# A change to a kernel

A Trainium2 kernel in raw Bass. Each change is traced through the code before it is run; then its result is given, and at the end why.

## The inputs

From the reference program:

~~~python
kernel_name = 'mk_seq_preln_d2_jaxref_r8_31c526'
~~~

The reference program's inputs, by name, type and shape:

~~~text
L0_attn_x: float32 [2, 1024, 128]
L0_attn_Wq: float32 [128, 128]
L0_attn_bq: float32 [128]
L0_attn_Wk: float32 [128, 128]
L0_attn_bk: float32 [128]
L0_attn_Wv: float32 [128, 128]
L0_attn_bv: float32 [128]
L0_attn_Wo: float32 [128, 128]
L0_attn_bo: float32 [128]
L0_ffn_w_gate: float32 [352, 128]
L0_ffn_w_up: float32 [352, 128]
L0_ffn_w_down: float32 [128, 352]
L1_attn_log_A: float32 [128, 32]
L1_attn_B_w: float32 [32, 128]
L1_attn_B_b: float32 [32]
L1_attn_C_w: float32 [32, 128]
L1_attn_C_b: float32 [32]
L1_attn_D_skip: float32 [128]
L1_attn_dt_w: float32 [128, 128]
L1_attn_dt_b: float32 [128]
L1_ffn_gate_w: float32 [128, 8]
L1_ffn_w1: float32 [8, 128, 512]
L1_ffn_b1: float32 [8, 512]
L1_ffn_w2: float32 [8, 512, 128]
L1_ffn_b2: float32 [8, 128]
~~~

## The kernel

This version passes the check below. Parts that the changes do not touch are left out, as marked.

~~~python
from contextlib import ExitStack
import numpy as np
import concourse.bass as bass
from concourse import mybir
F32 = mybir.dt.float32
BF16 = mybir.dt.bfloat16
F32R = mybir.dt.float32r
ALU = mybir.AluOpType
ACT = mybir.ActivationFunctionType
AX = mybir.AxisListType
P = 128
BATCH = 2
SEQ = 1024
TOKENS = BATCH * SEQ
D = 128
TILES = TOKENS // P
BANK = 512
CHUNKS = TOKENS // BANK
EPS = 1e-5
HEADS = 16
HD = D // HEADS
QUAD = 4
PASSES = BATCH * HEADS // QUAD
QC = QUAD * HD
KT = SEQ // P
PARTS = 3
PROD = PARTS * PARTS * HD
ROWS = 96
ATT_SCALE = 1.0 / float(np.sqrt(np.float32(HD)))
VW = 16
STEPS = 2 * KT
MAX_TILES = 2
SETS = 3
MIDS = [0.25, 0.75, 1.25, 1.75, 2.5, 3.5, 5.0]
HELPED = 3
JUMPS = [0.5, 0.5, 0.5, 0.5, 1.0, 1.0, 2.0]
FFN = 352
PEEL = 8
RING = 4
QB = 16
NSTATE = 32
EXPERTS = 8
HIDDEN = 512
HT = HIDDEN // P
UNITS = 2 * CHUNKS
WF = 6 * D + FFN
QMAX = 4 * FFN
def build_kernel(nc, i, out):
    ctx = ExitStack()
    def sb(name, shape, dt=F32):
        return ctx.enter_context(nc.sbuf_tensor(name, shape, dt))
    def sem(name):
        return ctx.enter_context(nc.semaphore(name))
    with ctx:
        ps = ctx.enter_context(nc.psum_tensor("ps", [P, 8, BANK], F32))
        x = sb("x", [P, TILES, D])
        xc = sb("xc", [P, TILES, D])
        sq = sb("sq", [P, TILES, D])
        xt = sb("xt", [P, TOKENS])
        ident = sb("ident", [P, P])
        stat = sb("stat", [P, 4, TILES])
        zero = sb("zero", [P, 2])
        borders = sb("borders", [P, 2])
        expo = sb("expo", [P, TILES])
        wf = sb("wf", [P, WF])
        wfq = sb("wfq", [P, WF])
        wgu_t = sb("wgu_t", [P, 2, FFN])
# ... lines 68 to 82 left out
        def sb(name, shape, dt=F32):
            return phase.enter_context(nc.sbuf_tensor(name, shape, dt))
# ... lines 85 to 107 left out
        rden = sb("rden", [P, BATCH, SEQ])
        num = sb("num", [P, TOKENS])
        phase.close()
        fa = sb("fa", [P, 2, QMAX])
        fx = sb("fx", [P, 2, QMAX])
        fs = sb("fs", [P, 2, QMAX], BF16)
        fg = sb("fg", [P, 4, QMAX], BF16)
        fg_high = sb("fg_high", [P, 2, 3, QMAX], BF16)
        fblk = sb("fblk", [P, 2, 3, QMAX // QB])
        silu = sb("silu", [P, 2, FFN])
        hid = sb("hid", [P, 2, 4 * FFN])
        hid_q = sb("hid_q", [P, 2, 4 * FFN])
        hid_t = sb("hid_t", [P, 3, BANK])
        phase.close()
        dbx = sb("dbx", [P, RING, SEQ])
        hst = sb("hst", [P, RING, SEQ])
        cbr = sb("cbr", [P, RING, SEQ])
# ... lines 125 to 153 left out
        q_dram = nc.dram_tensor("q_dram", (PASSES, 2, PARTS, QC, BANK), BF16, kind="Internal").ap()
        k_dram = nc.dram_tensor("k_dram", (PASSES, 2, PARTS, QC, BANK), BF16, kind="Internal").ap()
        o_dram = nc.dram_tensor("o_dram", (PASSES, P, SEQ), F32, kind="Internal").ap()
        c_dram = nc.dram_tensor("c_dram", (EXPERTS, TOKENS), F32, kind="Internal").ap()
        s_dram = nc.dram_tensor("s_dram", (BATCH, NSTATE, SEQ), F32, kind="Internal").ap()
        r_dram = nc.dram_tensor("r_dram", (BATCH, HEADS, SEQ), F32, kind="Internal").ap()
# ... lines 160 to 165 left out
        s_normed = sem("s_normed")
        s_turned = sem("s_turned")
        s_xt = sem("s_xt")
# ... lines 169 to 184 left out
        s_qk = [sem(f"s_qk{n}") for n in range(SETS)]
# ... lines 186 to 200 left out
        s_y = sem("s_y")
        s_res = sem("s_res")
        s_out = sem("s_out")
        s_wf = sem("s_wf")
        s_wfz = sem("s_wfz")
        s_high_act = sem("s_high_act")
        s_high_pool = sem("s_high_pool")
        s_border = sem("s_border")
        s_blk = sem("s_blk")
        s_ss = sem("s_ss")
        s_qx = sem("s_qx")
        s_qa = sem("s_qa")
        s_quant = sem("s_quant")
        s_wft_ps = sem("s_wft_ps")
        s_wft = sem("s_wft")
        s_gu = sem("s_gu")
        s_silu = sem("s_silu")
        s_hid = sem("s_hid")
        s_ht_ps = sem("s_ht_ps")
# ... lines 220 to 274 left out
        count = {"dve": 0, "pool": 0}
        def dve_step(ins):
            count["dve"] += 1
            ins.then_inc(s_v1, 1)
            nc.vector.wait_ge(s_v1, count["dve"])
        def pool_step(ins):
            count["pool"] += 1
            ins.then_inc(s_p1, 1)
            nc.gpsimd.wait_ge(s_p1, count["pool"])
        def bc(ap2, n):
            return ap2.unsqueeze(2).to_broadcast([ap2.shape[0], ap2.shape[1], n])
        def abar(slot):
            return ps[:, 2 + 2 * (slot % 2):4 + 2 * (slot % 2), :].rearrange("p k t -> p (k t)")
        def norm_dve_a(k, h):
            a, b = h * TILES // 2, (h + 1) * TILES // 2
            dve_step(nc.vector.tensor_reduce(stat[:, 0, a:b], x[:, a:b, :], AX.X, ALU.add))
            dve_step(nc.vector.tensor_scalar(stat[:, 1, a:b], stat[:, 0, a:b], 1.0 / D, None, ALU.mult))
            if k:
                nc.vector.wait_ge(s_turned, 4 * k)
            nc.vector.tensor_tensor(xc[:, a:b, :], x[:, a:b, :], bc(stat[:, 1, a:b], D),
                                    ALU.subtract).then_inc(s_centred, 1)
        def norm_dve_var(k, h):
            a, b = h * TILES // 2, (h + 1) * TILES // 2
            nc.vector.wait_ge(s_squared, 2 * k + h + 1)
            nc.vector.tensor_reduce(stat[:, 2, a:b], sq[:, a:b, :], AX.X, ALU.add).then_inc(s_var, 1)
        def norm_dve_scale(k, h):
            a, b = h * TILES // 2, (h + 1) * TILES // 2
            u = 2 * k + h
            nc.vector.wait_ge(s_rstd, u + 1)
            nc.vector.wait_ge(s_centred, u + 1)
            nc.vector.tensor_tensor(xc[:, a:b, :], xc[:, a:b, :], bc(stat[:, 3, a:b], D),
                                    ALU.mult).then_inc(s_normed, 1)
        def norm_dve_b(k, h):
            norm_dve_var(k, h)
            norm_dve_scale(k, h)
        def norm_act(k, h):
            a, b = h * TILES // 2, (h + 1) * TILES // 2
            u = 2 * k + h
            nc.scalar.wait_ge(s_centred, u + 1)
            if k:
                nc.scalar.wait_ge(s_var, u - 1)
            if k == 2:
                nc.scalar.wait_ge(s_turned, 8)
            nc.scalar.activation(sq[:, a:b, :], xc[:, a:b, :], ACT.Square).then_inc(s_squared, 1)
        def norm_pool(k, h):
            a, b = h * TILES // 2, (h + 1) * TILES // 2
            u = 2 * k + h
            nc.gpsimd.wait_ge(s_var, u + 1)
            if k:
                nc.gpsimd.wait_ge(s_normed, u - 1)
            pool_step(nc.gpsimd.tensor_scalar(stat[:, 3, a:b], stat[:, 2, a:b], 1.0 / D, EPS, ALU.mult, ALU.add))
            nc.gpsimd.tensor_tensor(stat[:, 3, a:b], stat[:, 3, a:b], expo[:, a:b], ALU.pow).then_inc(s_rstd, 1)
        def turn_pe(k, g, bank=None):
            bank = g if bank is None else bank
            nc.tensor.wait_ge(s_normed, 2 * k + g // 2 + 1)
            if k:
                nc.tensor.wait_ge(s_xt, 4 * (k - 1) + g + 1)
            for j in range(4):
                mm = nc.tensor.transpose(ps[:, bank, j * P:(j + 1) * P], xc[:, 4 * g + j, :], ident[:])
            mm.then_inc(s_turned, 1)
        def turn_act(k, g, bank=None):
            bank = g if bank is None else bank
            nc.scalar.wait_ge(s_turned, 4 * k + g + 1)
            if k == 2:
                nc.scalar.wait_ge(s_gu, TILES)
            if k == 3:
                nc.scalar.wait_ge(s_skip, BATCH)
            nc.scalar.activation(xt[:, g * BANK:(g + 1) * BANK], ps[:, bank, :], ACT.Copy).then_inc(s_xt, 1)
        X_PIECE = (1, 3)
        HID_PIECE = (2, 4, 5, 6)
        def blocks(ap):
            return ap.rearrange("p (b k) -> p b k", k=QB)
        def x_half(t, h):
            return t[:, 8 * h:8 * h + 8, :].rearrange("p t c -> p (t c)")
        def quant_scale(n, src, ready=None):
            w = src.shape[1]
            blk = fblk[:, n % 2, :, 0:w // QB]
            if ready:
                nc.vector.wait_ge(*ready)
            if n >= 2:
                nc.vector.wait_ge(s_quant, n - 1)
            dve_step(nc.vector.tensor_reduce(blk[:, 0], blocks(src), AX.X, ALU.max, apply_absolute_value=True))
            dve_step(nc.vector.tensor_scalar(blk[:, 1], blk[:, 0], 1.0 / 6.0, 1e-12, ALU.mult, ALU.max))
            nc.vector.reciprocal(blk[:, 2], blk[:, 1]).then_inc(s_blk, 1)
        def quant_pool(n, src):
            w = src.shape[1]
            nc.gpsimd.wait_ge(s_blk, n + 1)
            if n >= 2:
                nc.gpsimd.wait_ge(s_quant, n - 1)
            nc.gpsimd.tensor_tensor(blocks(fx[:, n % 2, 0:w]), blocks(src), bc(fblk[:, n % 2, 2, 0:w // QB], QB),
                                    ALU.mult).then_inc(s_qx, 1)
            nc.gpsimd.wait_ge(s_qa, 2 * (n + 1))
            if n >= HELPED:
                nc.gpsimd.wait_ge(s_qx, n + 1)
                nc.gpsimd.tensor_scalar(fg_high[:, n % 2, 0, 0:w], fa[:, n % 2, 0:w], MIDS[4], JUMPS[4], ALU.is_gt,
                                        ALU.mult).then_inc(s_high_pool, 1)
                nc.gpsimd.wait_ge(s_high_pool, n - HELPED + 1)
            nc.gpsimd.tensor_tensor(blocks(fx[:, n % 2, 0:w]), blocks(fs[:, n % 2, 0:w]),
                                    bc(fblk[:, n % 2, 1, 0:w // QB], QB), ALU.mult).then_inc(s_ss, 1)
        def quant_act(n, w):
            nc.scalar.wait_ge(s_qx, n + 1)
            if n >= 2:
                nc.scalar.wait_ge(s_quant, n - 1)
                nc.scalar.wait_ge(s_ss, n - 1)
            nc.scalar.activation(fa[:, n % 2, 0:w], fx[:, n % 2, 0:w], ACT.Abs).then_inc(s_qa, 1)
            nc.scalar.activation(fs[:, n % 2, 0:w], fx[:, n % 2, 0:w], ACT.Sign).then_inc(s_qa, 1)
        def borders_act(n, w):
            nc.scalar.wait_ge(s_qa, 2 * (n + 1))
            for m in range(2):
                high = fg_high[:, n % 2, 1 + m, 0:w]
                nc.scalar.activation(high, fa[:, n % 2, 0:w], ACT.Sign, bias=borders[:, m:m + 1]).then_inc(s_border, 1)
                nc.scalar.wait_ge(s_border, 2 * (n - HELPED) + m + 1)
                nc.scalar.activation(high, high, ACT.Relu, scale=JUMPS[5 + m]).then_inc(s_high_act, 1)
        def quant_grid(n, dst, free=None, between=None, before_last=None):
            w = dst.shape[1]
            a = fa[:, n % 2, 0:w]
            g = [fg[:, m, 0:w] for m in range(4)] + [fg_high[:, n % 2, m, 0:w] for m in range(3)]
            nc.vector.wait_ge(s_qa, 2 * (n + 1))
            if n:
                nc.vector.wait_ge(s_quant, n)
            for m in range(7 if n < HELPED else 4):
                ins = nc.vector.tensor_scalar(g[m], a, MIDS[m], JUMPS[m], ALU.is_gt, ALU.mult)
            dve_step(ins)
            if between:
                between()
            if n >= HELPED:
                nc.vector.wait_ge(s_high_act, 2 * (n - HELPED + 1))
            for m in (0, 2, 5):
                ins = nc.vector.tensor_tensor(g[m], g[m], g[m + 1], ALU.add)
            dve_step(ins)
            dve_step(nc.vector.tensor_tensor(g[0], g[0], g[2], ALU.add))
            dve_step(nc.vector.tensor_tensor(g[0], g[0], g[5], ALU.add))
            if n >= HELPED:
                nc.vector.wait_ge(s_high_pool, n - HELPED + 1)
            dve_step(nc.vector.tensor_tensor(g[0], g[0], g[4], ALU.add))
            if before_last:
                before_last()
            if free:
                nc.vector.wait_ge(*free)
            nc.vector.wait_ge(s_ss, n + 1)
            nc.vector.tensor_tensor(dst, g[0], fx[:, n % 2, 0:w], ALU.mult).then_inc(s_quant, 1)
        N_CONST = 6 + 4 + 2
        N_W34 = 3 + 16 + 6
        LOADS = 16 * (2 * (PARTS + 1) + 1)
# ... lines 419 to 480 left out
            def store_out(it, half):
                sp.wait_ge(s_o, 2 * it + half + 2)
                sp.dma_start(o_dram[bass.ds(it, 1), :, half * BANK:(half + 1) * BANK].rearrange("o r t -> (o r) t"),
                             o_sb[:, half, :]).then_inc(s_o_out[half], 16)
# ... lines 485 to 497 left out
            def one_pass(it, p, more, again=None):
                if more:
                    store_maxima(it + 1, (p + 1) % SETS, 0)
                store_out(it, 0)
                if again is not None:
                    sp.wait_ge(s_pv, STEPS * (it + 1))
                    load(again, p)
                store_out(it, 1)
                if more:
                    store_maxima(it + 1, (p + 1) % SETS, 1)
# ... lines 508 to 526 left out
            def load_expert(e, p):
                sp.dma_start(w12[p][:, 0], i["L1_ffn_w1"][bass.ds(e, 1)].rearrange("o c h -> c (o h)")).then_inc(s_w12[p], 16)
                sp.dma_start(w12[p][:, 1].rearrange("p (t c) -> p t c", c=D),
                             i["L1_ffn_w2"][bass.ds(e, 1)].rearrange("o (t p) c -> p (o t) c", p=P)).then_inc(s_w12[p], 16)
            def load_gate(e, p):
                sp.dma_start(gate[:, p], c_dram[bass.ds(e, 1)].to_broadcast([P, TOKENS])).then_inc(s_gate[p], 16)
# ... lines 533 to 535 left out
            def load_c(b, n, slot):
                m = NSTATE * b + n
                if not (isinstance(m, int) and m < RING):
                    sp.wait_ge(s_hc, m - RING + 1)
                sp.dma_start(cbr[:, slot], s_dram[b, bass.ds(n, 1)].to_broadcast([P, SEQ])).then_inc(s_c[slot], 16)
# ... lines 541 to 567 left out
        @block.gpsimd
        def _(pool):
            nc.gpsimd.memset(zero[:], 0.0)
            for n in range(2):
                nc.gpsimd.memset(borders[:, n:n + 1], -MIDS[5 + n])
            nc.gpsimd.memset(fill[:, 0], 0.0)
            nc.gpsimd.memset(fill[:, 1], 1.0).then_inc(s_fill, 1)
            pool_step(nc.gpsimd.memset(expo[:], -0.5))
            for h in range(2):
                norm_pool(0, h)
            pool.wait_ge(s_rstd, 2)
            for n in range(SETS):
                ins = nc.gpsimd.memset(vq[n][:], 1.0)
            pool_step(ins)
            def third_part(u):
                b = u % 2
                pool.wait_ge(s_rest, u + 1)
                pool.wait_ge(s_part2, u + 1)
                nc.gpsimd.tensor_tensor(parts[:, u % CHUNKS, 2], rest[:, b], parts[:, u % CHUNKS, 1], ALU.subtract).then_inc(s_part3, 1)
            for u in range(2 * CHUNKS):
                b = u % 2
                pool.wait_ge(s_part1, u + 1)
                if u >= 2:
                    pool.wait_ge(s_part3, u - 1)
                nc.gpsimd.tensor_tensor(rest[:, b], rot[:, b, 2], parts[:, u % CHUNKS, 0], ALU.subtract).then_inc(s_rest, 1)
                if u:
                    third_part(u - 1)
            third_part(2 * CHUNKS - 1)
            def values(it, p):
                nc.gpsimd.tensor_copy(vq[p][:, :, :, 0:HD], v[:, bass.ds(it, 1)].rearrange(
                    "p o k (h d) -> p (o k) h d", d=HD)).then_inc(s_vq, 1)
            pool.wait_ge(s_v, 4)
            for p in range(SETS):
                values(p, p)
            with pool.Fori(1, PASSES // SETS) as r:
                for p in range(SETS):
                    pool.wait_ge(s_pv, STEPS * (SETS * (r - 1) + p + 1))
                    values(SETS * r + p, p)
            for p in range(PASSES % SETS):
                pool.wait_ge(s_pv, STEPS * (SETS * (PASSES // SETS - 1) + p + 1))
                values(PASSES - PASSES % SETS + p, p)
            hidden_slot = lambda g: hid[:, g % 2]
            norm_pool(1, 0)
            pool.wait_ge(s_qk[SETS - 1], LOADS * (PASSES // SETS + 1))
            quant_pool(0, wf[:])
            quant_pool(1, x_half(xc, 0))
            quant_pool(2, hidden_slot(0))
            norm_pool(1, 1)
            quant_pool(3, x_half(xc, 1))
            for g in range(1, 4):
                quant_pool(HID_PIECE[g], hidden_slot(g))
            norm_pool(2, 0)
            norm_pool(2, 1)
            def outflow(b, n, slot, turn):
                m = NSTATE * b + n
                pool.wait_ge(s_scan, m + 1)
                pool.wait_ge(s_c[slot], 16 * (NSTATE // RING * b + turn + 1))
                if not (isinstance(m, int) and m < RING):
                    pool.wait_ge(s_y3, m - RING + 1)
                nc.gpsimd.tensor_tensor(hc[:, slot], hst[:, slot], cbr[:, slot], ALU.mult).then_inc(s_hc, 1)
            for b in range(BATCH):
                if b == 0:
# ... lines 630 to 634 left out
            def split_weights(e, p):
                pool.wait_ge(s_w12[p], 16 * (e + 2 - p))
                nc.gpsimd.tensor_tensor(w12_h[:, p], w12[p], zero[:].unsqueeze(2).to_broadcast([P, 2, HIDDEN]),
                                        ALU.subtract).then_inc(s_w_h, 1)
                pool.wait_ge(s_w_h, e + 1)
                nc.gpsimd.tensor_tensor(w12_l[:, p], w12[p], w12_h[:, p].bitcast(F32), ALU.subtract).then_inc(s_w_l, 1)
# ... lines 641 to 652 left out
        def _(act):
# ... lines 654 to 659 left out
            def second_part(u):
                act.wait_ge(s_rest, u + 1)
                nc.scalar.activation(parts[:, u % CHUNKS, 1], rest[:, u % 2], ACT.Copy).then_inc(s_part2, 1)
# ... lines 663 to 676 left out
            def one_pass(it, first, between={}):
                for s in range(STEPS):
                    if s in between:
                        between[s]()
                    for j in range(4):
                        n = 4 * s + j
                        if j == 0 and s >= 2:
                            act.wait_ge(s_pv, STEPS * it + s - 1)
                        act.wait_ge(s_st, 4 * STEPS * it + n + 1)
                        nc.scalar.activation(prob[:, n % 8], ps[:, 4 + (first + n) % 3], ACT.Exp,
                                             scale=ATT_SCALE).then_inc(s_exp, 1)
                    if s == KT:
                        evacuate(it, 0)
                evacuate(it, 1)
            def evacuate(it, half):
                act.wait_ge(s_pv, STEPS * it + KT * (half + 1))
                act.wait_ge(s_o_out[half], 16 * (it + 1))
                nc.scalar.activation(o_sb[:, half], ps[:, 7], ACT.Copy).then_inc(s_o, 1)
# ... lines 695 to 699 left out
            one_pass(PASSES - 2, 0)
            def turned_weights():
                act.wait_ge(s_wft_ps, 1)
                nc.scalar.activation(wgu_t[:], ps[:, 1:3, 0:FFN], ACT.Copy).then_inc(s_wft, 1)
                nc.scalar.activation(wd_t[:, 0:2], ps[:, 3, 0:2 * D].rearrange("p (t c) -> p t c", c=D), ACT.Copy).then_inc(s_wft, 1)
                nc.scalar.activation(wd_t[0:FFN - 2 * P, 2], ps[0:FFN - 2 * P, 3, 2 * D:3 * D], ACT.Copy).then_inc(s_wft, 1)
            def turned_x(g, bank):
                act.wait_ge(s_turned, 4 + g + 1)
                act.wait_ge(s_v_ps, 4)
                nc.scalar.activation(xt[:, g * BANK:(g + 1) * BANK], ps[:, bank, :], ACT.Copy).then_inc(s_xt, 1)
            def turned_hidden(g):
                for j in range(3):
                    rows = min(P, FFN - j * P)
                    act.wait_ge(s_ht_ps, 3 * g + j + 1)
                    if g:
                        act.wait_ge(s_down, g)
                    nc.scalar.activation(hid_t[0:rows, j], ps[0:rows, 4 + j], ACT.Copy).then_inc(s_ht, 1)
            def silus(t0, t1):
                for t in range(t0, t1):
                    act.wait_ge(s_gu, t + 1)
                    if t >= 2:
                        act.wait_ge(s_hid, t - 1)
                    nc.scalar.activation(silu[:, t % 2], ps[:, 2 * (t % 2), 0:FFN], ACT.Silu).then_inc(s_silu, 1)
            one_pass(PASSES - 1, 4 * STEPS, {
                4: lambda: norm_act(1, 0),
                7: lambda: quant_act(0, WF),
                10: lambda: quant_act(1, TOKENS // 2),
                13: turned_weights})
            turned_x(0, 0)
            turned_x(1, 1)
            silus(0, 4)
            quant_act(2, QMAX)
            norm_act(1, 1)
            silus(4, 8)
            quant_act(3, TOKENS // 2)
            borders_act(3, TOKENS // 2)
            turned_hidden(0)
            quant_act(4, QMAX)
            borders_act(4, QMAX)
            turned_x(2, 4)
            turned_x(3, 5)
            silus(8, 16)
            quant_act(5, QMAX)
            borders_act(5, QMAX)
            turned_hidden(1)
            quant_act(6, QMAX)
            borders_act(6, QMAX)
            norm_act(2, 0)
            turned_hidden(2)
            act.wait_ge(s_dtw_ps, 1)
            nc.scalar.activation(ssm_t[:], ps[:, 0, 0:3 * D].rearrange("p (t c) -> p t c", c=D), ACT.Copy).then_inc(s_dtw, 1)
            nc.scalar.activation(b1t[:, 0:EXPERTS * HT], ps[:, 0, 3 * D:3 * D + EXPERTS * HT], ACT.Copy).then_inc(s_dtw, 1)
            nc.scalar.activation(sel_b[:], sel[:], ACT.Copy).then_inc(s_selb, 1)
            turn_act(2, 0)
            turn_act(2, 1)
            turned_hidden(3)
            def z_projected(c):
                w = slice(c * BANK, (c + 1) * BANK)
                act.wait_ge(s_zps, 3 * c + 1)
                nc.scalar.activation(zt[:, w], ps[:, 3], ACT.Identity, bias=cols[:, 0:1]).then_inc(s_z, 1)
            def softplus_exp(b):
                w = slice(b * SEQ, (b + 1) * SEQ)
                act.wait_ge(s_z, 2 * (b + 1))
                nc.scalar.activation(dt[:, w], zt[:, w], ACT.Abs).then_inc(s_e, 1)
                act.wait_ge(s_e, 2 * b + 1)
                nc.scalar.activation(dt[:, w], dt[:, w], ACT.Exp, scale=-1.0).then_inc(s_e, 1)
            def first_parts(b):
                w = slice(b * SEQ, (b + 1) * SEQ)
                act.wait_ge(s_bc, 4 * (b + 1))
                nc.scalar.activation(bcp[:, w], bc32[:, 0, w], ACT.Copy).then_inc(s_bp, 1)
# ... lines 770 to 775 left out
            def second_parts(b):
                w = slice(b * SEQ, (b + 1) * SEQ)
                act.wait_ge(s_rest3, b + 1)
                nc.scalar.activation(bcp[64:P, w], bc32[64:P, 0, w], ACT.Copy).then_inc(s_bp2, 1)
# ... lines 780 to 810 left out
            def turn_and_round(g):
                turn_act(3, g)
                nc.scalar.activation(xh[:, g * BANK:(g + 1) * BANK], ps[:, g], ACT.Copy).then_inc(s_xh, 1)
# ... lines 814 to 854 left out
        def _(dve):
# ... lines 856 to 903 left out
            with dve.Fori(1, PASSES - 1) as it:
                maxima(it)
            def inverse_denominators(b):
                dve.wait_ge(s_od[b], 16)
                nc.vector.reciprocal(den[:, b], den[:, b]).then_inc(s_rden, 1)
            def attention_out(b):
                w = slice(b * SEQ, (b + 1) * SEQ)
                dve.wait_ge(s_ready, b + 1)
                nc.vector.tensor_tensor(num[:, w], num[:, w], rden[:, b], ALU.mult).then_inc(s_att, 1)
                for g in (2 * b, 2 * b + 1):
                    dve_step(nc.vector.tensor_tensor(x[:, 4 * g:4 * g + 4, :], x[:, 4 * g:4 * g + 4, :],
                                                     bo_all[:].unsqueeze(1).to_broadcast([P, 4, D]), ALU.add))
                    dve.wait_ge(s_y, g + 1)
                    nc.vector.tensor_tensor(x[:, 4 * g:4 * g + 4, :], x[:, 4 * g:4 * g + 4, :],
                                            ps[:, 4 * b + g % 2, :].rearrange("p (t c) -> p t c", c=D), ALU.add).then_inc(s_res, 1)
            inverse_denominators(0)
            maxima(PASSES - 1)
            attention_out(0)
            dve.wait_ge(s_res, 2)
            norm_dve_a(1, 0)
            dve.wait_ge(s_qk[SETS - 1], LOADS * (PASSES // SETS + 1))
            quant_scale(0, wf[:], (s_wf, 16 * 5))
            norm_dve_b(1, 0)
            quant_scale(1, x_half(xc, 0), (s_normed, 3))
            quant_grid(0, wfq[:])
            quant_grid(1, x_half(sq, 0))
            inverse_denominators(1)
            def hidden(g):
                for t in range(4 * g, 4 * g + 4):
                    dve.wait_ge(s_silu, t + 1)
                    if g >= 2:
                        dve.wait_ge(s_qx, HID_PIECE[g - 2] + 1)
                    nc.vector.tensor_tensor(hid[:, g % 2, (t % 4) * FFN:(t % 4 + 1) * FFN], silu[:, t % 2],
                                            ps[:, 2 * (t % 2) + 1, 0:FFN], ALU.mult).then_inc(s_hid, 1)
                quant_scale(HID_PIECE[g], hid[:, g % 2], (s_hid, 4 * g + 4))
            def down(g):
                dve.wait_ge(s_down, g + 1)
                nc.vector.tensor_tensor(x[:, 4 * g:4 * g + 4, :], x[:, 4 * g:4 * g + 4, :],
                                        ps[:, 7].rearrange("p (t c) -> p t c", c=D), ALU.add).then_inc(s_res, 1)
            hidden(0)
            attention_out(1)
            dve.wait_ge(s_res, 4)
            norm_dve_a(1, 1)
            norm_dve_var(1, 1)
            quant_grid(2, hid_q[:, 0])
            norm_dve_scale(1, 1)
            quant_scale(3, x_half(xc, 1), (s_normed, 4))
            hidden(1)
            quant_grid(3, x_half(sq, 1))
            down(0)
            quant_grid(4, hid_q[:, 1])
            hidden(2)
            hidden(3)
            quant_grid(5, hid_q[:, 0], (s_ht_ps, 3))
            down(1)
            dve.wait_ge(s_res, 6)
            norm_dve_a(2, 0)
            quant_grid(6, hid_q[:, 1], (s_ht_ps, 6), lambda: norm_dve_var(2, 0), lambda: norm_dve_scale(2, 0))
            down(2)
            def bc_projected(c):
                w = slice(c * BANK, (c + 1) * BANK)
                for n in range(2):
                    dve.wait_ge(s_zps, 3 * c + n + 2)
                    nc.vector.tensor_scalar(bc32[:, n, w], ps[:, 2 - n], cols[:, 1 + n:2 + n], None, ALU.add).then_inc(s_bc, 1)
            def softplus_u(b):
                w = slice(b * SEQ, (b + 1) * SEQ)
                dve.wait_ge(s_e, 2 * b + 2)
                nc.vector.tensor_scalar(dtx[:, w], dt[:, w], 1.0, None, ALU.add).then_inc(s_u, 1)
                dve.wait_ge(s_bp, b + 1)
                nc.vector.tensor_tensor(bc32[64:P, 0, w], bc32[64:P, 0, w], bcp[64:P, w], ALU.subtract).then_inc(s_rest3, 1)
            def softplus_lost(b):
                w = slice(b * SEQ, (b + 1) * SEQ)
                dve.wait_ge(s_u, b + 1)
                dve_step(nc.vector.scalar_tensor_tensor(dt[:, w], dtx[:, w], 1.0, dt[:, w], ALU.subtract, ALU.subtract))
            def softplus_dt(b):
                w = slice(b * SEQ, (b + 1) * SEQ)
                dve.wait_ge(s_ln, b + 1)
                dve_step(nc.vector.tensor_tensor(dt[:, w], ln_u[:], dt[:, w], ALU.subtract))
                nc.vector.scalar_tensor_tensor(dt[:, w], zt[:, w], 0.0, dt[:, w], ALU.max, ALU.add).then_inc(s_dt, 1)
            def inflow_factor(b):
                w = slice(b * SEQ, (b + 1) * SEQ)
# ... lines 985 to 1054 left out
            def lower_x(c):
                w = slice(c * BANK, (c + 1) * BANK)
                dve.wait_ge(s_xh, c + 1)
                nc.vector.tensor_tensor(xl[:, w], xt[:, w], xh[:, w].bitcast(F32), ALU.subtract).then_inc(s_xl, 1)
# ... lines 1059 to 1063 left out
            def next_bias(e, p):
                nc.vector.tensor_scalar(b1_now[:, p], b1t[:, bass.ds(HT * e, HT)], 1.0, None, ALU.mult).then_inc(s_b1_now, 1)
# ... lines 1066 to 1116 left out
            def add_experts(c):
                dve.wait_ge(s_back, c + 1)
                nc.vector.tensor_tensor(x[:, 4 * c:4 * c + 4, :], x[:, 4 * c:4 * c + 4, :],
                                        ps[:, 4 + c % 2].rearrange("p (t c) -> p t c", c=D), ALU.add).then_inc(s_final, 1)
# ... lines 1121 to 1144 left out
        def _(pe):
# ... lines 1146 to 1183 left out
            def one_pass(it, p, first, more, loads=None, between={}):
                for s in range(STEPS):
                    if s in between:
                        between[s]()
                    half, kt = divmod(s, KT)
                    if kt == 0:
                        pe.wait_ge(s_nrow[half], 64 * (it + 1))
                    if more and s == 0:
                        pe.wait_ge(s_qk[(p + 1) % SETS], LOADS * loads)
                    todo = [(MAX_TILES * s + n // 2, n % 2) for n in range(2 * MAX_TILES)] if more else []
                    for j in range(QUAD):
                        n = 4 * s + j
                        if n >= 3:
                            pe.wait_ge(s_exp, 4 * STEPS * it + n - 2)
                        nc.tensor.matmul(ps[:, 4 + (first + n) % 3], ks[p][:, kt // 4, j, kt % 4 * P:(kt % 4 + 1) * P],
                                         qs[p][:, half, j, :], start=True, stop=True).then_inc(s_st, 1)
                        for t, kk in todo[len(todo) * j // 4:len(todo) * (j + 1) // 4]:
                            score_half(it + 1, (p + 1) % SETS, t, kk)
                        if s >= 1 and j == (QUAD - 1 if more else QUAD - 2):
                            products(it, p, s - 1)
                products(it, p, STEPS - 1)
# ... lines 1205 to 1224 left out
            def project_out(b):
                pe.wait_ge(s_att, b + 1)
                if b:
                    pe.wait_ge(s_exp, 4 * STEPS * PASSES)
                for g in (2 * b, 2 * b + 1):
                    for j in range(4):
                        t = 4 * g + j
                        mm = nc.tensor.matmul(ps[:, 4 * b + g % 2, j * P:(j + 1) * P], num[:, t * P:(t + 1) * P], wt[:, 5, :],
                                              start=True, stop=True)
                    mm.then_inc(s_y, 1)
            def turn_weights():
                pe.wait_ge(s_quant, 1)
                pe.wait_ge(s_res, 2)
                for n in range(2):
                    for j in range(3):
# ... lines 1240 to 1245 left out
                mm.then_inc(s_wft_ps, 1)
            def turn_x(g, bank):
                for j in range(4):
                    mm = nc.tensor.transpose(ps[:, bank, j * P:(j + 1) * P], sq[:, 4 * g + j, :], ident[:])
                mm.then_inc(s_turned, 1)
            def gate_up(g):
                for t in range(4 * g, 4 * g + 4):
                    pe.wait_ge(s_xt, 4 + (2 if g < 2 else g + 1))
                    if t >= 2:
                        pe.wait_ge(s_hid, t - 1)
                    for n in range(2):
                        mm = nc.tensor.matmul(ps[:, 2 * (t % 2) + n, 0:FFN], xt[:, t * P:(t + 1) * P], wgu_t[:, n, :],
                                              start=True, stop=True)
                    mm.then_inc(s_gu, 1)
            def turn_hidden(g):
                pe.wait_ge(s_quant, HID_PIECE[g] + 1)
                for j in range(3):
                    rows = min(P, FFN - j * P)
                    if g:
                        pe.wait_ge(s_ht, 3 * g - 3 + j + 1)
                    for t in range(4):
                        mm = nc.tensor.transpose(ps[0:rows, 4 + j, t * P:(t + 1) * P],
                                                 hid_q[:, g % 2, t * FFN + j * P:t * FFN + j * P + rows], ident[:])
                    mm.then_inc(s_ht_ps, 1)
            def down(g):
                pe.wait_ge(s_ht, 3 * g + 3)
                if g:
                    pe.wait_ge(s_res, 4 + g)
                else:
                    pe.wait_ge(s_o, 2 * PASSES + 1)
                for t in range(4):
                    for j in range(3):
                        rows = min(P, FFN - j * P)
                        mm = nc.tensor.matmul(ps[:, 7, t * D:(t + 1) * D], hid_t[0:rows, j, t * P:(t + 1) * P],
                                              wd_t[0:rows, j, :], start=(j == 0), stop=(j == 2))
                mm.then_inc(s_down, 1)
            one_pass(PASSES - 1, 1, 4 * STEPS, False, between={1: lambda: project_out(0), 13: turn_weights})
            pe.wait_ge(s_quant, 2)
            turn_x(0, 0)
            pe.wait_ge(s_wft, 3)
            turn_x(1, 1)
            gate_up(0)
            project_out(1)
            gate_up(1)
            pe.wait_ge(s_res, 4)
            turn_hidden(0)
            down(0)
            pe.wait_ge(s_quant, 4)
            turn_x(2, 4)
            turn_x(3, 5)
            gate_up(2)
            gate_up(3)
            turn_hidden(1)
            down(1)
            pe.wait_ge(s_w34, 16 * N_W34)
            pe.wait_ge(s_hid, TILES)
            nc.tensor.transpose(ps[:, 0, 0:D], wdt[:], ident[:])
            for n in range(2):
                nc.tensor.transpose(ps[:, 0, (n + 1) * D:(n + 2) * D], wbc[:, n], ident[:])
# ... lines 1305 to 1312 left out
            def project(c):
                pe.wait_ge(s_xt, 8 + max(c, 1) + 1)
                for n in range(3):
                    if c:
# ... lines 1317 to 1360 left out
            LAG = RING - 1
# ... lines 1362 to 1380 left out
            def split_product(dst, w_h, w_l, r_h, r_l, start, stop):
                nc.tensor.matmul(dst, w_l, r_h, start=start, stop=False)
                nc.tensor.matmul(dst, w_h, r_l, start=False, stop=False)
                return nc.tensor.matmul(dst, w_h, r_h, start=False, stop=stop)
# ... lines 1385 to 1460 left out
def constants():
# ... lines 1462 to 1466 left out
    order = np.arange(P).reshape(HEADS // QUAD, QUAD, HD).transpose(0, 2, 1).ravel()
# ... lines 1468 to 1474 left out
    return {
# ... lines 1476 to 1479 left out
        "cos": np.tile(np.cos(ang), (HEADS, 1)).astype(f32)[order],
        "sin": np.tile(np.sin(ang) * sign, (HEADS, 1)).astype(f32)[order],
    }
def kernel(**inputs):
# ... lines 1484 to 1487 left out
    for name, a in {**inputs, **constants()}.items():
        a = np.ascontiguousarray(a)
        arrays["in_" + name] = a
        aps[name] = nc.dram_tensor("in_" + name, a.shape, mybir.dt.from_np(a.dtype), kind="ExternalInput").ap()
    out = nc.dram_tensor("out_x", (BATCH, SEQ, D), F32, kind="ExternalOutput").ap()
# ... lines 1493 to 1496 left out
~~~

## The check

Each version is built for the chip and then run in the instruction-level simulator with its race detector on. The run must end, and the outputs must be finite and agree with the reference within bounds. A version can fail by a data race, a semaphore race, a deadlock, NaN or inf, wrong values, a read of memory that it has not written, or a refusal by the build. The simulator fills memory that was never written with NaN and refuses most reads of bytes that still belong to an earlier tile.

## Change 1, to the kernel above

~~~diff
--- before.py
+++ after.py
@@ -5,6 +5,7 @@
 F32 = mybir.dt.float32
 BF16 = mybir.dt.bfloat16
 F32R = mybir.dt.float32r
+I32 = mybir.dt.int32
 ALU = mybir.AluOpType
 ACT = mybir.ActivationFunctionType
 AX = mybir.AxisListType
@@ -31,9 +32,10 @@
 STEPS = 2 * KT
 MAX_TILES = 2
 SETS = 3
-MIDS = [0.25, 0.75, 1.25, 1.75, 2.5, 3.5, 5.0]
-HELPED = 3
-JUMPS = [0.5, 0.5, 0.5, 0.5, 1.0, 1.0, 2.0]
+BELOW = float(np.nextafter(np.float32(1.0), np.float32(0.0)))
+EXP_BITS = 0x7F800000
+HALF_BIT = 0x00400000
+PAIRS = TILES // 2
 FFN = 352
 PEEL = 8
 RING = 4
@@ -60,7 +62,6 @@
         ident = sb("ident", [P, P])
         stat = sb("stat", [P, 4, TILES])
         zero = sb("zero", [P, 2])
-        borders = sb("borders", [P, 2])
         expo = sb("expo", [P, TILES])
         wf = sb("wf", [P, WF])
         wfq = sb("wfq", [P, WF])
@@ -108,16 +109,13 @@
         rden = sb("rden", [P, BATCH, SEQ])
         num = sb("num", [P, TOKENS])
         phase.close()
-        fa = sb("fa", [P, 2, QMAX])
         fx = sb("fx", [P, 2, QMAX])
-        fs = sb("fs", [P, 2, QMAX], BF16)
-        fg = sb("fg", [P, 4, QMAX], BF16)
-        fg_high = sb("fg_high", [P, 2, 3, QMAX], BF16)
+        fe = sb("fe", [P, 2, QMAX])
         fblk = sb("fblk", [P, 2, 3, QMAX // QB])
-        silu = sb("silu", [P, 2, FFN])
-        hid = sb("hid", [P, 2, 4 * FFN])
-        hid_q = sb("hid_q", [P, 2, 4 * FFN])
+        hid = sb("hid", [P, 2, QMAX])
+        hid_q = sb("hid_q", [P, 2, QMAX])
         hid_t = sb("hid_t", [P, 3, BANK])
+        gu = sb("gu", [P, 2, 2, QMAX])
         phase.close()
         dbx = sb("dbx", [P, RING, SEQ])
         hst = sb("hst", [P, RING, SEQ])
@@ -203,13 +201,6 @@
         s_out = sem("s_out")
         s_wf = sem("s_wf")
         s_wfz = sem("s_wfz")
-        s_high_act = sem("s_high_act")
-        s_high_pool = sem("s_high_pool")
-        s_border = sem("s_border")
-        s_blk = sem("s_blk")
-        s_ss = sem("s_ss")
-        s_qx = sem("s_qx")
-        s_qa = sem("s_qa")
         s_quant = sem("s_quant")
         s_wft_ps = sem("s_wft_ps")
         s_wft = sem("s_wft")
@@ -289,7 +280,7 @@
             a, b = h * TILES // 2, (h + 1) * TILES // 2
             dve_step(nc.vector.tensor_reduce(stat[:, 0, a:b], x[:, a:b, :], AX.X, ALU.add))
             dve_step(nc.vector.tensor_scalar(stat[:, 1, a:b], stat[:, 0, a:b], 1.0 / D, None, ALU.mult))
-            if k:
+            if k % 2:
                 nc.vector.wait_ge(s_turned, 4 * k)
             nc.vector.tensor_tensor(xc[:, a:b, :], x[:, a:b, :], bc(stat[:, 1, a:b], D),
                                     ALU.subtract).then_inc(s_centred, 1)
@@ -314,7 +305,7 @@
             if k:
                 nc.scalar.wait_ge(s_var, u - 1)
             if k == 2:
-                nc.scalar.wait_ge(s_turned, 8)
+                nc.scalar.wait_ge(s_turned, 4 * k + 2 * (h - 1))
             nc.scalar.activation(sq[:, a:b, :], xc[:, a:b, :], ACT.Square).then_inc(s_squared, 1)
         def norm_pool(k, h):
             a, b = h * TILES // 2, (h + 1) * TILES // 2
@@ -336,83 +327,39 @@
             bank = g if bank is None else bank
             nc.scalar.wait_ge(s_turned, 4 * k + g + 1)
             if k == 2:
-                nc.scalar.wait_ge(s_gu, TILES)
+                nc.scalar.wait_ge(s_gu, PAIRS * (1 + g // 2))
             if k == 3:
                 nc.scalar.wait_ge(s_skip, BATCH)
             nc.scalar.activation(xt[:, g * BANK:(g + 1) * BANK], ps[:, bank, :], ACT.Copy).then_inc(s_xt, 1)
-        X_PIECE = (1, 3)
-        HID_PIECE = (2, 4, 5, 6)
+        X_PIECE = (1, 4)
+        HID_PIECE = (2, 3, 5, 6)
         def blocks(ap):
             return ap.rearrange("p (b k) -> p b k", k=QB)
         def x_half(t, h):
             return t[:, 8 * h:8 * h + 8, :].rearrange("p t c -> p (t c)")
-        def quant_scale(n, src, ready=None):
+        def quant(n, src, dst, ready, free=None, scaled=None, before_last=None):
             w = src.shape[1]
             blk = fblk[:, n % 2, :, 0:w // QB]
-            if ready:
-                nc.vector.wait_ge(*ready)
+            q, e = fx[:, n % 2, 0:w], fe[:, n % 2, 0:w]
+            nc.vector.wait_ge(*ready)
             if n >= 2:
                 nc.vector.wait_ge(s_quant, n - 1)
             dve_step(nc.vector.tensor_reduce(blk[:, 0], blocks(src), AX.X, ALU.max, apply_absolute_value=True))
             dve_step(nc.vector.tensor_scalar(blk[:, 1], blk[:, 0], 1.0 / 6.0, 1e-12, ALU.mult, ALU.max))
-            nc.vector.reciprocal(blk[:, 2], blk[:, 1]).then_inc(s_blk, 1)
-        def quant_pool(n, src):
-            w = src.shape[1]
-            nc.gpsimd.wait_ge(s_blk, n + 1)
-            if n >= 2:
-                nc.gpsimd.wait_ge(s_quant, n - 1)
-            nc.gpsimd.tensor_tensor(blocks(fx[:, n % 2, 0:w]), blocks(src), bc(fblk[:, n % 2, 2, 0:w // QB], QB),
-                                    ALU.mult).then_inc(s_qx, 1)
-            nc.gpsimd.wait_ge(s_qa, 2 * (n + 1))
-            if n >= HELPED:
-                nc.gpsimd.wait_ge(s_qx, n + 1)
-                nc.gpsimd.tensor_scalar(fg_high[:, n % 2, 0, 0:w], fa[:, n % 2, 0:w], MIDS[4], JUMPS[4], ALU.is_gt,
-                                        ALU.mult).then_inc(s_high_pool, 1)
-                nc.gpsimd.wait_ge(s_high_pool, n - HELPED + 1)
-            nc.gpsimd.tensor_tensor(blocks(fx[:, n % 2, 0:w]), blocks(fs[:, n % 2, 0:w]),
-                                    bc(fblk[:, n % 2, 1, 0:w // QB], QB), ALU.mult).then_inc(s_ss, 1)
-        def quant_act(n, w):
-            nc.scalar.wait_ge(s_qx, n + 1)
-            if n >= 2:
-                nc.scalar.wait_ge(s_quant, n - 1)
-                nc.scalar.wait_ge(s_ss, n - 1)
-            nc.scalar.activation(fa[:, n % 2, 0:w], fx[:, n % 2, 0:w], ACT.Abs).then_inc(s_qa, 1)
-            nc.scalar.activation(fs[:, n % 2, 0:w], fx[:, n % 2, 0:w], ACT.Sign).then_inc(s_qa, 1)
-        def borders_act(n, w):
-            nc.scalar.wait_ge(s_qa, 2 * (n + 1))
-            for m in range(2):
-                high = fg_high[:, n % 2, 1 + m, 0:w]
-                nc.scalar.activation(high, fa[:, n % 2, 0:w], ACT.Sign, bias=borders[:, m:m + 1]).then_inc(s_border, 1)
-                nc.scalar.wait_ge(s_border, 2 * (n - HELPED) + m + 1)
-                nc.scalar.activation(high, high, ACT.Relu, scale=JUMPS[5 + m]).then_inc(s_high_act, 1)
-        def quant_grid(n, dst, free=None, between=None, before_last=None):
-            w = dst.shape[1]
-            a = fa[:, n % 2, 0:w]
-            g = [fg[:, m, 0:w] for m in range(4)] + [fg_high[:, n % 2, m, 0:w] for m in range(3)]
-            nc.vector.wait_ge(s_qa, 2 * (n + 1))
-            if n:
-                nc.vector.wait_ge(s_quant, n)
-            for m in range(7 if n < HELPED else 4):
-                ins = nc.vector.tensor_scalar(g[m], a, MIDS[m], JUMPS[m], ALU.is_gt, ALU.mult)
-            dve_step(ins)
-            if between:
-                between()
-            if n >= HELPED:
-                nc.vector.wait_ge(s_high_act, 2 * (n - HELPED + 1))
-            for m in (0, 2, 5):
-                ins = nc.vector.tensor_tensor(g[m], g[m], g[m + 1], ALU.add)
-            dve_step(ins)
-            dve_step(nc.vector.tensor_tensor(g[0], g[0], g[2], ALU.add))
-            dve_step(nc.vector.tensor_tensor(g[0], g[0], g[5], ALU.add))
-            if n >= HELPED:
-                nc.vector.wait_ge(s_high_pool, n - HELPED + 1)
-            dve_step(nc.vector.tensor_tensor(g[0], g[0], g[4], ALU.add))
+            dve_step(nc.vector.reciprocal(blk[:, 2], blk[:, 1]))
+            dve_step(nc.vector.scalar_tensor_tensor(blocks(q), blocks(src), BELOW, bc(blk[:, 2], QB), ALU.mult, ALU.mult))
+            if scaled:
+                scaled()
+            dve_step(nc.vector.tensor_scalar(e.bitcast(I32), q.bitcast(I32), EXP_BITS, HALF_BIT,
+                                             ALU.bitwise_and, ALU.bitwise_or))
+            dve_step(nc.vector.tensor_scalar(e, e, 1.5, 2.0 ** 22, ALU.max, ALU.mult))
+            dve_step(nc.vector.tensor_tensor(q, q, e, ALU.add))
+            dve_step(nc.vector.tensor_tensor(q, q, e, ALU.subtract))
             if before_last:
                 before_last()
             if free:
                 nc.vector.wait_ge(*free)
-            nc.vector.wait_ge(s_ss, n + 1)
-            nc.vector.tensor_tensor(dst, g[0], fx[:, n % 2, 0:w], ALU.mult).then_inc(s_quant, 1)
+            nc.vector.tensor_tensor(blocks(dst), blocks(q), bc(blk[:, 1], QB), ALU.mult).then_inc(s_quant, 1)
         N_CONST = 6 + 4 + 2
         N_W34 = 3 + 16 + 6
         LOADS = 16 * (2 * (PARTS + 1) + 1)
@@ -568,8 +515,6 @@
         @block.gpsimd
         def _(pool):
             nc.gpsimd.memset(zero[:], 0.0)
-            for n in range(2):
-                nc.gpsimd.memset(borders[:, n:n + 1], -MIDS[5 + n])
             nc.gpsimd.memset(fill[:, 0], 0.0)
             nc.gpsimd.memset(fill[:, 1], 1.0).then_inc(s_fill, 1)
             pool_step(nc.gpsimd.memset(expo[:], -0.5))
@@ -606,16 +551,8 @@
             for p in range(PASSES % SETS):
                 pool.wait_ge(s_pv, STEPS * (SETS * (PASSES // SETS - 1) + p + 1))
                 values(PASSES - PASSES % SETS + p, p)
-            hidden_slot = lambda g: hid[:, g % 2]
             norm_pool(1, 0)
-            pool.wait_ge(s_qk[SETS - 1], LOADS * (PASSES // SETS + 1))
-            quant_pool(0, wf[:])
-            quant_pool(1, x_half(xc, 0))
-            quant_pool(2, hidden_slot(0))
             norm_pool(1, 1)
-            quant_pool(3, x_half(xc, 1))
-            for g in range(1, 4):
-                quant_pool(HID_PIECE[g], hidden_slot(g))
             norm_pool(2, 0)
             norm_pool(2, 1)
             def outflow(b, n, slot, turn):
@@ -714,37 +651,32 @@
                     if g:
                         act.wait_ge(s_down, g)
                     nc.scalar.activation(hid_t[0:rows, j], ps[0:rows, 4 + j], ACT.Copy).then_inc(s_ht, 1)
-            def silus(t0, t1):
-                for t in range(t0, t1):
-                    act.wait_ge(s_gu, t + 1)
-                    if t >= 2:
-                        act.wait_ge(s_hid, t - 1)
-                    nc.scalar.activation(silu[:, t % 2], ps[:, 2 * (t % 2), 0:FFN], ACT.Silu).then_inc(s_silu, 1)
+            def evacuated(p):
+                g, m = divmod(p, 2)
+                w = slice(m * 2 * FFN, (m + 1) * 2 * FFN)
+                if g >= 2:
+                    act.wait_ge(s_hid, 2 * g - 2)
+                act.wait_ge(s_gu, 2 * p + 1)
+                nc.scalar.activation(gu[:, g % 2, 0, w].rearrange("p (t c) -> p t c", c=FFN), ps[:, 0:2, 0:FFN],
+                                     ACT.Silu).then_inc(s_silu, 1)
+                act.wait_ge(s_gu, 2 * p + 2)
+                nc.scalar.activation(gu[:, g % 2, 1, w].rearrange("p (t c) -> p t c", c=FFN), ps[:, 2:4, 0:FFN],
+                                     ACT.Copy).then_inc(s_silu, 1)
             one_pass(PASSES - 1, 4 * STEPS, {
                 4: lambda: norm_act(1, 0),
-                7: lambda: quant_act(0, WF),
-                10: lambda: quant_act(1, TOKENS // 2),
-                13: turned_weights})
-            turned_x(0, 0)
-            turned_x(1, 1)
-            silus(0, 4)
-            quant_act(2, QMAX)
+                9: turned_weights,
+                13: lambda: (turned_x(0, 0), turned_x(1, 1))})
+            for p in range(4):
+                evacuated(p)
+            turned_hidden(0)
             norm_act(1, 1)
-            silus(4, 8)
-            quant_act(3, TOKENS // 2)
-            borders_act(3, TOKENS // 2)
-            turned_hidden(0)
-            quant_act(4, QMAX)
-            borders_act(4, QMAX)
+            turned_hidden(1)
             turned_x(2, 4)
             turned_x(3, 5)
-            silus(8, 16)
-            quant_act(5, QMAX)
-            borders_act(5, QMAX)
-            turned_hidden(1)
-            quant_act(6, QMAX)
-            borders_act(6, QMAX)
+            evacuated(4)
             norm_act(2, 0)
+            for p in range(5, PAIRS):
+                evacuated(p)
             turned_hidden(2)
             act.wait_ge(s_dtw_ps, 1)
             nc.scalar.activation(ssm_t[:], ps[:, 0, 0:3 * D].rearrange("p (t c) -> p t c", c=D), ACT.Copy).then_inc(s_dtw, 1)
@@ -922,44 +854,33 @@
             dve.wait_ge(s_res, 2)
             norm_dve_a(1, 0)
             dve.wait_ge(s_qk[SETS - 1], LOADS * (PASSES // SETS + 1))
-            quant_scale(0, wf[:], (s_wf, 16 * 5))
-            norm_dve_b(1, 0)
-            quant_scale(1, x_half(xc, 0), (s_normed, 3))
-            quant_grid(0, wfq[:])
-            quant_grid(1, x_half(sq, 0))
-            inverse_denominators(1)
-            def hidden(g):
-                for t in range(4 * g, 4 * g + 4):
-                    dve.wait_ge(s_silu, t + 1)
-                    if g >= 2:
-                        dve.wait_ge(s_qx, HID_PIECE[g - 2] + 1)
-                    nc.vector.tensor_tensor(hid[:, g % 2, (t % 4) * FFN:(t % 4 + 1) * FFN], silu[:, t % 2],
-                                            ps[:, 2 * (t % 2) + 1, 0:FFN], ALU.mult).then_inc(s_hid, 1)
-                quant_scale(HID_PIECE[g], hid[:, g % 2], (s_hid, 4 * g + 4))
+            quant(0, wf[:], wfq[:], (s_wf, 16 * 5), scaled=lambda: norm_dve_var(1, 0), before_last=lambda: norm_dve_scale(1, 0))
+            quant(1, x_half(xc, 0), x_half(sq, 0), (s_normed, 3))
+            def hidden(g, **order):
+                for m in range(2):
+                    p = 2 * g + m
+                    w = slice(m * 2 * FFN, (m + 1) * 2 * FFN)
+                    dve.wait_ge(s_silu, 2 * p + 2)
+                    nc.vector.tensor_tensor(hid[:, g % 2, w], gu[:, g % 2, 0, w], gu[:, g % 2, 1, w],
+                                            ALU.mult).then_inc(s_hid, 1)
+                quant(HID_PIECE[g], hid[:, g % 2], hid_q[:, g % 2], (s_hid, 2 * g + 2), **order)
             def down(g):
                 dve.wait_ge(s_down, g + 1)
                 nc.vector.tensor_tensor(x[:, 4 * g:4 * g + 4, :], x[:, 4 * g:4 * g + 4, :],
                                         ps[:, 7].rearrange("p (t c) -> p t c", c=D), ALU.add).then_inc(s_res, 1)
-            hidden(0)
+            hidden(0, scaled=lambda: inverse_denominators(1))
             attention_out(1)
             dve.wait_ge(s_res, 4)
             norm_dve_a(1, 1)
-            norm_dve_var(1, 1)
-            quant_grid(2, hid_q[:, 0])
-            norm_dve_scale(1, 1)
-            quant_scale(3, x_half(xc, 1), (s_normed, 4))
-            hidden(1)
-            quant_grid(3, x_half(sq, 1))
+            hidden(1, scaled=lambda: norm_dve_var(1, 1), before_last=lambda: norm_dve_scale(1, 1))
             down(0)
-            quant_grid(4, hid_q[:, 1])
-            hidden(2)
-            hidden(3)
-            quant_grid(5, hid_q[:, 0], (s_ht_ps, 3))
+            quant(4, x_half(xc, 1), x_half(sq, 1), (s_normed, 4))
             down(1)
             dve.wait_ge(s_res, 6)
             norm_dve_a(2, 0)
-            quant_grid(6, hid_q[:, 1], (s_ht_ps, 6), lambda: norm_dve_var(2, 0), lambda: norm_dve_scale(2, 0))
+            hidden(2, free=(s_ht_ps, 3), scaled=lambda: norm_dve_var(2, 0), before_last=lambda: norm_dve_scale(2, 0))
             down(2)
+            hidden(3, free=(s_ht_ps, 6))
             def bc_projected(c):
                 w = slice(c * BANK, (c + 1) * BANK)
                 for n in range(2):
@@ -1248,14 +1169,15 @@
                 for j in range(4):
                     mm = nc.tensor.transpose(ps[:, bank, j * P:(j + 1) * P], sq[:, 4 * g + j, :], ident[:])
                 mm.then_inc(s_turned, 1)
-            def gate_up(g):
-                for t in range(4 * g, 4 * g + 4):
-                    pe.wait_ge(s_xt, 4 + (2 if g < 2 else g + 1))
-                    if t >= 2:
-                        pe.wait_ge(s_hid, t - 1)
-                    for n in range(2):
-                        mm = nc.tensor.matmul(ps[:, 2 * (t % 2) + n, 0:FFN], xt[:, t * P:(t + 1) * P], wgu_t[:, n, :],
-                                              start=True, stop=True)
+            def gate_up(p):
+                if p % 4 == 0:
+                    pe.wait_ge(s_xt, 4 + p // 2 + 2)
+                for n in range(2):
+                    if p:
+                        pe.wait_ge(s_silu, 2 * p - 1 + n)
+                    for t in range(2):
+                        mm = nc.tensor.matmul(ps[:, 2 * n + t, 0:FFN], xt[:, (2 * p + t) * P:(2 * p + t + 1) * P],
+                                              wgu_t[:, n, :], start=True, stop=True)
                     mm.then_inc(s_gu, 1)
             def turn_hidden(g):
                 pe.wait_ge(s_quant, HID_PIECE[g] + 1)
@@ -1279,26 +1201,27 @@
                         mm = nc.tensor.matmul(ps[:, 7, t * D:(t + 1) * D], hid_t[0:rows, j, t * P:(t + 1) * P],
                                               wd_t[0:rows, j, :], start=(j == 0), stop=(j == 2))
                 mm.then_inc(s_down, 1)
-            one_pass(PASSES - 1, 1, 4 * STEPS, False, between={1: lambda: project_out(0), 13: turn_weights})
-            pe.wait_ge(s_quant, 2)
-            turn_x(0, 0)
+            def turn_first_x():
+                pe.wait_ge(s_quant, 2)
+                turn_x(0, 0)
+                pe.wait_ge(s_wft, 3)
+                turn_x(1, 1)
+            one_pass(PASSES - 1, 1, 4 * STEPS, False, between={1: lambda: project_out(0), 8: turn_weights, 12: turn_first_x})
             pe.wait_ge(s_wft, 3)
-            turn_x(1, 1)
-            gate_up(0)
+            for p in range(4):
+                gate_up(p)
             project_out(1)
-            gate_up(1)
-            pe.wait_ge(s_res, 4)
             turn_hidden(0)
             down(0)
-            pe.wait_ge(s_quant, 4)
+            turn_hidden(1)
+            down(1)
+            pe.wait_ge(s_quant, X_PIECE[1] + 1)
             turn_x(2, 4)
             turn_x(3, 5)
-            gate_up(2)
-            gate_up(3)
-            turn_hidden(1)
-            down(1)
+            for p in range(4, PAIRS):
+                gate_up(p)
             pe.wait_ge(s_w34, 16 * N_W34)
-            pe.wait_ge(s_hid, TILES)
+            pe.wait_ge(s_silu, 2 * PAIRS)
             nc.tensor.transpose(ps[:, 0, 0:D], wdt[:], ident[:])
             for n in range(2):
                 nc.tensor.transpose(ps[:, 0, (n + 1) * D:(n + 2) * D], wbc[:, n], ident[:])
~~~

### Trace

1. The diff in order.
   - Constants: I32, BELOW, EXP_BITS, HALF_BIT, PAIRS = 8 come in; MIDS, JUMPS, HELPED go.
   - Buffers: `borders`, `fa`, `fs`, `fg`, `fg_high`, `silu` go; `fe` and `gu` [P,2,2,1408] come.
   - Seven semaphores go (`s_blk`, `s_ss`, `s_qx`, `s_qa` and others).
   - `norm_dve_a`: the `s_turned` wait holds for odd k only. `norm_act`: k == 2 waits for 6 or 8.
   - `turn_act`: `s_gu` threshold is 8 or 16. Piece numbers become X (1,4), HID (2,3,5,6).
   - `quant` replaces five helpers and runs on Vector alone.
   - Pool loses the quant calls. Scalar gets `evacuated(p)` on banks 0:2 and 2:4, with a new order.
   - Vector has a new order of quant, hidden, down and attention_out.
   - Tensor: `gate_up(p)` by pairs; turn_first_x inside the pass; the sequence after the pass changes, and `pe.wait_ge(s_res, 4)` goes.

2. Space. The old phase held 5*11264 + 5632 + 16896 + 2112 + 2816 + 6144 = 89920 bytes. The new one holds 4*11264 + 2112 + 6144 + 22528 = 75840. It shrinks, so room is no issue. Offsets move: `fx` 0, `fe` 11264, `fblk` 22528, `hid` 24640, `hid_q` 35904, `hid_t` 47168, `gu` 53312. During the last attention pass only `fx`, `fe`, `fblk` are written, up to 24640, inside the range to 58432 that the old quant used behind the same `s_qk` wait. `gu` slot 1 reaches 75840 before attention_out(1); the attention buffers' offsets are left out, so this overlap is not judged.

3. Does the rounding arithmetic give the same grid? For q in [1,2), `e` is 1.5 after the masks, then 1.5*2^22, whose spacing is 0.5. For [2,4) the spacing is 1, for [4,8) it is 2. Below 1 the `max` with 1.5 gives 0.5, and q = 0 is held there too. The result is 0, 0.5, 1, 1.5, 2, 3, 4, 6. An old threshold was strict, so a tie at 0.75 went down; BELOW makes 0.75 slightly smaller before the add, and it goes down as well. The sign is kept because q is signed. "DVE: scalar operands, raw-bit mode" in the Trainium skill says that an immediate is a raw 32-bit pattern in bit-vector mode, so 0x7F800000 acts as a mask. The grid agrees.

4. Order inside `quant`. Each dependent step is a `dve_step` with its own wait. `scaled` runs after q is complete. The last multiply increments `s_quant`. For n = 2 the wait is `s_quant` >= 1, which covers slot 0 of n = 0; for n = 6 it is 5. Calls run 0, 1, 2, 3, 4, 5, 6, in agreement with the piece tuples.

5. Does the in-pass part hang? Tensor step 8 waits `s_quant` 1. Vector's quant(0) needs `s_squared` 3, which comes from Scalar's step 4, and `s_rstd` 3 from Pool. Scalar's step 4 needs scores of steps 0 to 3 only. Tensor step 12 needs `s_quant` 2, Vector only, then `s_wft` 3 from Scalar's step 9, whose scores Tensor has already issued. Scalar's step 13 needs `s_turned` 6 from step 12. No cycle is visible (part of turn_weights is left out).

6. Banks 0 to 3 under gate_up. p = 0 waits `s_xt` 6, so banks 0 and 1 have been read by turned_x, and `s_wft` 3 frees banks 1 to 3. p = 1 waits `s_silu` 1 for banks 0, 1 and 2 for banks 2, 3. p = 7 waits 13 and 14, which are p = 6's two evacuations. The closing `pe.wait_ge(s_silu, 2 * PAIRS)` is 16 and covers bank 0 for the `wdt` transpose.

7. `gu`, `hid` and counts. evacuated(4) waits `s_hid` 2, so both halves of g = 0 have been read; evacuated(6) waits 4. `hid` slot 0 is rewritten by hidden(2) after quant(2) has stepped past its reads. `hid_q` slot 0 is rewritten behind `s_ht_ps` 3, slot 1 behind 6. `s_gu` reaches 8 after pair 3, whose tiles 0 to 7 fill exactly the `xt` columns that turn_act(2,0) and (2,1) overwrite.

8. The relaxed norm waits. For k = 2, `xc` half 0 was last read by quant(1) on Vector itself, since turn_x reads `sq`. norm_act(2,0) writes `sq` half 0 after `s_turned` 6, i.e. turn_x(0) and turn_x(1). Half 1 waits 8. These hold.

9. Banks 4 and 5 after the pass. project_out(1) writes `ps[:, 4 * b + g % 2, ...]`, banks 4 and 5, and raises `s_y` to 3 and 4. Vector's attention_out(1) waits `s_y` and reads those banks into `x`, then raises `s_res` to 3 and 4. Next on Tensor now stands turn_hidden(0), which writes `ps[0:rows, 4 + j, ...]`, banks 4, 5, 6. What keeps it behind Vector's reads? The old code had `pe.wait_ge(s_res, 4)` directly before it; the diff removes that line.

10. Could the wait inside turn_hidden(0) stand in? It is `pe.wait_ge(s_quant, HID_PIECE[g] + 1)`, value 3. Vector's new order is hidden(0), which contains the whole of quant(2), then attention_out(1). So `s_quant` reaches 3 before attention_out(1) begins. Indeed project_out(1) itself waits `s_att` 2, incremented after quant(2), so the `s_quant` wait has always passed by then. `if g:` skips the `s_ht` wait for g = 0. In the old order quant_grid(2) stood after `dve.wait_ge(s_res, 4)`, so the value also implied the reads; that is gone.

11. Any indirect order? Between the last matmul of project_out(1) and the first transpose into bank 4, Tensor executes only that satisfied wait. down(0)'s `s_o` wait and `s_ht` 3 come later. Scalar's turned_hidden(0) waits only `s_ht_ps` and writes `hid_t`. Vector meanwhile must do its `bo_all` add, wait for `s_y` 3, then read bank 4; then the same for bank 5. Tensor's overwrite of bank 4, and of bank 5 with j = 1, is unordered with those reads. "PSUM — Partial Sum Buffer" in the Trainium skill says that two engines on one bank and quadrant at once raise a collision, and that accesses must be guarded by bank and quadrant. turned_hidden(0) on Scalar also reads bank 4 unordered with Vector's read.

12. Remaining places. Bank 7: down(1) waits `s_res` 5, from down(0). turn_x(2, 4) and (3, 5) write banks 4, 5 after down(1), which needed `s_ht` 6, so the copies of g = 1 are finished. turn_hidden(2) waits `s_ht` 4 and up, but banks 4, 5 then hold x pieces; gate_up(4) waits `s_xt` 8, after both were read. These are closed. Tensor's lines 1305 to 1312, with the later turns, are left out.

13. Weighing. The arithmetic, slots and counts hold on the printed lines. The missing order between turn_hidden(0) and attention_out(1) exists on every schedule, and the detector should meet it on banks 4 and 5 before any final value can be compared. Wrong residual values would be the later consequence. The forecast is a data race in PSUM.

Verdict before the run: it fails with a data race (chance of passing: 4 in 100).

### Result

The version failed with a data race.

~~~text
PsumBankConflict: PSUM bank conflict (core 0): DVE READ(ps) and the earlier PE WRITE(ps) both use PSUM bank 4, partitions 0-31, and nothing orders them: the earlier instruction is PE instruction #1645 and engine DVE is only synchronized with PE instructions through #1637.
Prior Instruction I-6550 :  PE Matmult out=[dt.float32@ps_set+2432:[[4096, 128], [1, 128]]] in=[dt.float32@ident_set:[[128, 128], [1, 128]], dt.float32@hid_q_set+1056:[[2816, 128], [1, 128]]] start_tensor_calc=True stop_tensor_calc=True is_transpose=True tile_size=(128, 128) tile_position=(0, 0)  update:S[s_ht_ps]++1
Current Instruction I-3378 : DVE TensorTensor wait:S[s_y]>=3 out=[dt.float32@x_set+1024:[[2048, 128], [1, 512]]] in=[dt.float32@x_set+1024:[[2048, 128], [1, 512]], dt.float32@ps_set+2048:[[4096, 128], [1, 512]]] op=AluOpType.add  update:S[s_res]++1
~~~

## Trying a fix

Step 9 found this. PE instruction #1645 is turn_hidden(0)'s transpose from `hid_q` into bank 4; the DVE read, behind `s_y` >= 3, is attention_out(1)'s first add. Tensor needs Vector's fourth `s_res` increment, raised after bank 5's read, before turn_hidden(0).

~~~diff
--- before.py
+++ after.py
@@ -1212,4 +1212,5 @@
                 gate_up(p)
             project_out(1)
+            pe.wait_ge(s_res, 4)
             turn_hidden(0)
             down(0)
~~~

`s_res` 4 follows both reads, so banks 4 and 5 are free when Tensor transposes. Vector reaches that count with only project_out(1), already issued, so no cycle appears; later printed counts are unchanged. The remaining risk is a second fault on left-out lines: a stale `s_hid` threshold, the order of the later turns, or state-phase buffers over the moved `hid_q`, `hid_t` and `gu`. A pass is more likely than not. Chance of passing: 79 in 100.

The patched version passed the check.

The run confirms that the restored wait closes the race and that the forecast's left-out-line risks brought no fault here; it was not run on a chip. This cures the fault and takes back one line of the change. It gives up the overlap of `turn_hidden(0)` with Vector's adds, its bank 6 transposes included. "with only project_out(1)" is too narrow: `hidden(0)` also waits for `s_silu` 2 and 4, which `gate_up(0)` and `gate_up(1)` feed.

## Why change 1 failed

Where one engine reads a PSUM bank and another rewrites it in the same quadrant, the rewrite must stand behind a wait, direct or through other engines, that rests on the last read. The Trainium skill's "PSUM — Partial Sum Buffer" asks for this guard by bank and quadrant. Before the change, Tensor's own `s_res` wait gave it, and `quant_grid(2, ...)` behind Vector's wait for `s_res` 4 gave it again. A chip could be harmed: a collision if the accesses overlap, or transposed hidden data added into `x` if the overwrite comes first (not run).

The trace in hindsight. The forecast was right, and steps 9 to 11 decided it. The "only" in step 5 is too narrow: Scalar's steps 2 and 3 also wait for `s_pv`, and its `norm_act(1, 0)` waits for `s_centred` 3, which rests on `project_out(0)` at Tensor's step 1. All of these come from earlier steps, so no cycle arises. Step 2 left open whether `gu` slot 1 overlaps attention buffers, and step 5 left part of turn_weights unread; both rested on left-out lines. The patched version differs only by the restored wait and passes, so neither brings a fault that the check reports. Scalar's read of bank 4 in step 11 is ordered there too, since `turned_hidden(0)` waits for `s_ht_ps`, raised only after the restored wait.

To carry over. When a consumer engine's work is reordered and a wait before a PSUM bank's reuse is dropped, check whether the semaphore values still awaited are raised after the last read of that bank in the new order. A value that implied the read before may now be reached ahead of it.
